# A change to a kernel

A Trainium2 kernel in raw Bass. Each change is traced through the code before it is run; then its result is given, and at the end why.

## The inputs

From the reference program:

~~~python
kernel_name = 'mk_flamingo_gated_d1_seqx_r8_0db9f5'
~~~

The reference program's inputs, by name, type and shape:

~~~text
x: float32 [32, 64, 512]
ctx_4096: float32 [32, 64, 512]
g_xattn: float32 [1]
g_ffn: float32 [1]
L0_xattn_Wq: float32 [512, 4096]
L0_xattn_Wk: float32 [512, 512]
L0_xattn_Wv: float32 [512, 512]
L0_xattn_Wo: float32 [4096, 512]
L0_ffn_router_w: float32 [512, 16]
L0_ffn_router_b: float32 [16]
L0_ffn_router_bias: float32 [16]
L0_ffn_ew1: float32 [16, 512, 128]
L0_ffn_eb1: float32 [16, 128]
L0_ffn_ew2: float32 [16, 512, 128]
L0_ffn_eb2: float32 [16, 128]
L0_ffn_ew3: float32 [16, 128, 512]
L0_ffn_eb3: float32 [16, 512]
L0_ffn_sw1: float32 [512, 256]
L0_ffn_sb1: float32 [256]
L0_ffn_sw2: float32 [512, 256]
L0_ffn_sb2: float32 [256]
L0_ffn_sw3: float32 [256, 512]
L0_ffn_sb3: float32 [512]
~~~

## The kernel

This version passes the check below. Parts that the changes do not touch are left out, as marked.

~~~python
from contextlib import ExitStack
import numpy as np
import concourse.bass as bass
import concourse.mybir as mybir
from concourse.alu_op_type import AluOpType as ALU
ACT = mybir.ActivationFunctionType
AX = mybir.AxisListType
F32 = mybir.dt.float32
F32R = mybir.dt.float32r
P = 128
BATCH = 32
SQ = 64
SC = 64
D = 512
# ... lines 15 to 18 left out
T = BATCH * SQ
TILES = T // P
OCTETS = T // 512
# ... lines 22 to 37 left out
    def sem(self, name):
        return self.stack.enter_context(self.nc.semaphore(name))
def f32(ap):
    return ap.bitcast(F32)
def first(i):
    return isinstance(i, int) and i == 0
# ... lines 44 to 47 left out
def stage_one(nc, a, common, scratch):
    y, ident, ones_r = common["y"], common["ident"], common["ones_r"]
    gain_attn, gain_ffn = common["gain_attn"], common["gain_ffn"]
    with ExitStack() as stack:
# ... lines 52 to 80 left out
        meanvar_made = b.sem("meanvar_made")
# ... lines 82 to 101 left out
        def _(sp):
# ... lines 103 to 107 left out
            for o in range(1, OCTETS):
                sp.wait_ge(x_in, 16 * o)
                sp.dma_start(y[:, 4 * o:4 * o + 4, :], x_v[o]).then_inc(x_in, 16)
            def octet(o, more):
                for u in range(UNITS):
# ... lines 113 to 118 left out
                    for bb in range(2):
                        batch = (i % 2) * 2 + bb
                        dst = scratch["v"][:, 2 * o + i // 2, src * 64:src * 64 + 64, batch]
# ... lines 122 to 124 left out
                for half in range(2):
                    for s, tok in enumerate((tok_hi, tok_lo)):
                        sp.dma_start(scratch["x"][2 * o + half, :, s],
                                     f32(tok[:, 1, :, 256 * half:256 * half + 256])).then_inc(x_stored, 16)
                for g in range(NKV):
                    sp.wait_ge(out_lo_made, JOBS * o + UNITS + 2 * g + 2)
                    sp.dma_start(scratch["k"][g, bass.ds(2 * o, 2)].rearrange("q p n -> p q n"),
                                 f32(k_out[g % 2][:]).rearrange("p q h b k -> p q (h b k)")
                                 ).then_inc(k_stored[g % 2], 16)
            with sp.Fori(0, OCTETS - 1) as o:
                octet(o, True)
            octet(OCTETS - 1, False)
            for i in range(2):
                sp.wait_ge(k_stored[i], 16 * OCTETS * NKV // 2)
                sp.wait_ge(v_stored[i], 16 * OCTETS * UNITS)
            sp.wait_ge(x_stored, 16 * 4 * OCTETS)
# ... lines 141 to 152 left out
        def _(act):
            def std_of(lo, hi):
                act.wait_ge(meanvar_made, hi)
                act.activation(std[:, lo:hi], mean_var[:, lo:hi, 1], ACT.Sqrt, bias=eps[:]).then_inc(std_made, 1)
# ... lines 157 to 161 left out
            std_of(0, 4)
# ... lines 163 to 165 left out
            def octet(o):
# ... lines 167 to 184 left out
                if first(o):
                    std_of(4, TILES)
# ... lines 187 to 196 left out
            with act.Fori(1, OCTETS) as o:
                octet(o)
        @block.vector
        def _(dve):
            def stats_of(lo, hi):
                for n in range(lo, hi):
                    dve.bn_stats(stats[:, n, :], y[:, n, :]).then_inc(stats_made, 1)
                for n in range(lo, hi):
                    dve.wait_ge(stats_made, n + 1)
                    dve.bn_aggr(mean_var[:, n, :], stats[:, n, :]).then_inc(meanvar_made, 1)
            def rstd_of(lo, hi, count):
                dve.wait_ge(std_made, count)
                dve.reciprocal(rstd[:, lo:hi], std[:, lo:hi]).then_inc(rstd_made, 1)
            dve.wait_ge(x_in, 16)
            stats_of(0, 4)
            rstd_of(0, 4, 1)
            dve.wait_ge(rstd_made, 1)
            def normalise(o, i):
                if not (first(o) and i < 2):
                    dve.wait_ge(transposed, UNITS * o + 2 * i - 2)
                n = 4 * o + i
                n = slice(n, n + 1) if first(o) else bass.ds(n, 1)
                dve.tensor_scalar(normed[i % 2][:], y[:, n, :].squeeze(1), mean_var[:, n, 0],
                                  rstd[:, n], ALU.subtract, ALU.mult).then_inc(normed_made, 1)
            def octet(o):
# ... lines 222 to 231 left out
                normalise(o, 0)
                normalise(o, 1)
# ... lines 234 to 237 left out
                for u in range(1, UNITS):
                    tok_low(u)
                    if u in (1, 3):
                        normalise(o, 2 + u // 2)
                    v_low(u - 1)
                    if first(o) and u < 7:
                        if u % 2:
                            dve.wait_ge(x_in, 16 * (u // 2 + 2))
                        stats_of(2 + 2 * u, 4 + 2 * u)
# ... lines 247 to 250 left out
                if first(o):
                    rstd_of(4, TILES, 2)
# ... lines 253 to 265 left out
            with dve.Fori(1, OCTETS) as o:
                octet(o)
        @block.tensor
        def _(pe):
# ... lines 270 to 314 left out
            with pe.Fori(1, OCTETS) as o:
# ... lines 316 to 327 left out
class Step:
    def __init__(self, t, j):
        self.t, self.j = t, j
        self.m = 8 * t + j
        plain = isinstance(t, int)
# ... lines 333 to 341 left out
    def at_least(self, m):
        return not isinstance(self.t, int) or self.m >= m
def stage_two(nc, a, common, scratch):
    y, ones_r, gain = common["y"], common["ones_r"], common["gain_attn"]
    with ExitStack() as stack:
# ... lines 347 to 351 left out
        w_raw = [b.sb(f"w_raw{i}", [P, 1024]) for i in range(2)]
# ... lines 353 to 389 left out
        shifted = b.sem("shifted")
        exp_made = b.sem("exp_made")
        p_lo_made = b.sem("p_lo_made")
        summed = b.sem("summed")
        sums_read = b.sem("sums_read")
        rsums_made = b.sem("rsums_made")
        rsum_rows_made = b.sem("rsum_rows_made")
        weighted = b.sem("weighted")
        o_made = b.sem("o_made")
        o_hi_made = b.sem("o_hi_made")
        o_lo_made = b.sem("o_lo_made")
        halves = b.sem("halves")
        added = b.sem("added")
        wq_v = a["L0_xattn_Wq"].rearrange("(c p) (g n) -> g p c n", p=P, g=NKV)
        wo_v = a["L0_xattn_Wo"].rearrange("(g h d) n -> g d h n", g=NKV, h=HG)
        PIECES = 8
        def piece_raw(i):
            shape = dict(c=C) if i < 4 else dict(c=2)
# ... lines 408 to 414 stand in the diff
                return [4, 5] if j == 3 else [6, 7]
            return []
        PER_OCTET = scratch["slots_x"].shape[0] // (STEPS // 8 * P)
        slots_v = scratch["slots_x"].rearrange("(t i p) d -> t p i d", i=PER_OCTET, p=P)
        block = stack.enter_context(nc.Block())
        @block.sync
        def _(sp):
            def load_piece(g, i):
                if not (first(g) and i < 2):
                    sp.wait_ge(w_lo_made, PIECES * g + i - 1)
                src = wq_v[g, :, :, 256 * i:256 * i + 256] if i < 4 else wo_v[g, :, 2 * i - 8:2 * i - 6, :]
                sp.dma_start(piece_raw(i), src).then_inc(raw_in[i % 2], 16)
            def load_xt(quad_in_head, parity):
                sp.dma_start(f32(xt[parity][:]), scratch["x"][quad_in_head]).then_inc(xt_in[parity], 16)
            def load_kt(g, quad_in_head, parity):
                sp.dma_start(f32(kt[parity][:]).rearrange("p h b k -> p (h b k)"),
# ... lines 431 to 442 stand in the diff
                    q = 2 * t + half
                    if isinstance(t, int) and q == QUADS * NKV - 1:
                        break
                    wraps = isinstance(o, int) and o == 3 and half == 1
                    next_quad = 0 if wraps else 2 * o + half + 1
                    head = g - 1 if isinstance(o, int) and o == 3 and not wraps else g
                    after = (2 * o + half + 2) % 8 if isinstance(o, int) else 2 * o + half + 2
                    if not (isinstance(t, int) and q + 2 >= QUADS * NKV):
                        sp.wait_ge(queries, 4 * q + 4)
                        load_xt(after, half)
                    if not first(q):
                        sp.wait_ge(scored, 4 * q)
                    load_kt(head, next_quad, 1 - half)
                    if not first(q):
                        sp.wait_ge(weighted, 4 * q)
                    load_vt(head, next_quad, 1 - half)
                    if half == 0 and isinstance(o, int) and o == 3 and not isinstance(t, int):
                        for i in range(4):
                            load_piece(g, i)
                    if half == 1 and isinstance(o, int) and o == 3 and not isinstance(t, int):
                        load_piece(g, 4)
                        load_piece(g, 5)
                    if half == 0 and isinstance(o, int) and o == 0 and not isinstance(t, int):
# ... lines 466 to 473 left out
        def _(pool):
            def step(m, parity):
                pool.wait_ge(scores_copied, m + 1)
                if not (isinstance(m, int) and m < 2):
# ... lines 478 to 490 left out
        def _(act):
            def split_piece(g, i):
                act.wait_ge(raw_in[i % 2], 16 * (4 * g + i // 2 + 1))
                if not first(g):
                    if i < 4:
                        act.wait_ge(queries, 32 * g - 4 + i + 1)
                    else:
                        act.wait_ge(halves, 32 * g - 1 + (i - 4) // 2)
                act.activation(piece_of(wq_hi, wo_hi, i), piece_raw(i), ACT.Copy).then_inc(w_hi_made, 1)
            def query_hi(quad, quad_parity, p):
                act.wait_ge(queries, 4 * quad + p + 1)
                if p == 0 and not (isinstance(quad, int) and quad < 2):
# ... lines 503 to 506 left out
            def step(s, o, g):
                m, j = s.m, s.j
                if s.exp:
                    r = (j + 1) % 2
                    act.wait_ge(shifted, m)
                    if s.at_least(3):
                        act.wait_ge(weighted, m - 2)
                    act.activation(p_hi[r][:], s_sb[r][:], ACT.Exp, scale=SCALE)
                    act.activation(s_sb[r][:], s_sb[r][:], ACT.Exp, scale=SCALE).then_inc(exp_made, 1)
                if s.scores:
                    act.wait_ge(scored, m + 1)
                    if s.at_least(2):
                        act.wait_ge(p_lo_made, m - 1)
                    act.activation(s_sb[j % 2][:], ps_s[j % 2][:], ACT.Copy).then_inc(scores_copied, 1)
                if s.pv:
                    act.wait_ge(o_made, m - 1)
                    if j % 2 == 0 and s.at_least(6):
                        act.wait_ge(halves, m - 4)
                    token = slice(64 * (j % 2), 64 * (j % 2) + 64)
                    act.activation(o_hi[1 - s.pair_parity][:, :, token], o_sb[:],
# ... lines 527 to 539 stand in the diff
        @block.vector
        def _(dve):
            def split_piece(g, i):
                dve.wait_ge(w_hi_made, PIECES * g + i + 1)
                dve.tensor_tensor(piece_of(wq_lo, wo_lo, i), piece_raw(i), f32(piece_of(wq_hi, wo_hi, i)),
                                  ALU.subtract).then_inc(w_lo_made, 1)
            def query_lo(quad, quad_parity, p):
                dve.wait_ge(q_hi_made, 4 * quad + p + 1)
                dve.tensor_tensor(q_lo[quad_parity][:, 2 * p:2 * p + 2, :],
                                  ps_q[p % 2][:].rearrange("p (h t) -> p h t", h=2),
                                  f32(q_hi[quad_parity][:, 2 * p:2 * p + 2, :]),
                                  ALU.subtract).then_inc(q_lo_made, 1)
            def add_pair(s, tile):
                dve.wait_ge(halves, s.m - 4)
                dve.scalar_tensor_tensor(out=y[:, tile, :], in0=ps_y[:], scalar=gain[:], in1=y[:, tile, :],
                                         op0=ALU.mult, op1=ALU.add).then_inc(added, 1)
            def step(s, o, g):
                m, j = s.m, s.j
                if s.add:
                    tile = 4 * o - 3 + j // 2
                    add_pair(s, tile % TILES if isinstance(tile, int) else tile)
# ... lines 561 to 565 left out
                    dve.wait_ge(summed, m - 1)
                    dve.tensor_reduce(sums[:], ps_sum[:].rearrange("p (k c) -> p k c", c=32), AX.X, ALU.max,
                                      apply_transpose=True).then_inc(sums_read, 1)
                    dve.wait_ge(sums_read, m - 1)
                    dve.reciprocal(rsums[:], sums[:]).then_inc(rsums_made, 1)
                    dve.wait_ge(rsums_made, m - 1)
                    dve.transpose(rsum_rows[:], rsums[:].unsqueeze(2).to_broadcast([P, 16, 32])
                                  ).then_inc(rsum_rows_made, 1)
                if s.exp:
                    dve.wait_ge(exp_made, m)
                    dve.tensor_tensor(p_lo[r][:], s_sb[r][:], f32(p_hi[r][:]), ALU.subtract).then_inc(p_lo_made, 1)
                if s.pv:
                    dve.wait_ge(rsum_rows_made, m - 1)
                    dve.wait_ge(weighted, m - 1)
                    dve.tensor_tensor(o_sb[:].rearrange("p h t -> p (h t)"), ps_o[j % 2][:], rsum_rows[:],
                                      ALU.mult).then_inc(o_made, 1)
                    dve.wait_ge(o_hi_made, m - 1)
                    token = slice(64 * (j % 2), 64 * (j % 2) + 64)
                    dve.tensor_tensor(o_lo[1 - s.pair_parity][:, :, token], o_sb[:],
# ... lines 585 to 597 stand in the diff
            add_pair(Step(16, 4), TILES - 1)
        @block.tensor
        def _(pe):
            def project_queries(quad, quad_parity, p):
                for h in range(2):
                    for c in range(C):
                        n = slice((2 * p + h) * DH, (2 * p + h + 1) * DH)
                        last = three_pass(pe, ps_q[p % 2][:, 256 * h:256 * h + 256], wq_hi[:, c, n], wq_lo[:, c, n],
                                          xt[quad_parity][:, 0, c, :], xt[quad_parity][:, 1, c, :],
                                          c == 0, c == C - 1)
                last.then_inc(queries, 1)
            def step(s, o, g):
                t, m, j = s.t, s.m, s.j
                last_octet = isinstance(o, int) and o == 3
                if s.pv:
                    batch, r = (j + 2) % 4, j % 2
                    quad_parity = ((j + 6) // 4) % 2
                    if batch == 0:
                        pe.wait_ge(vt_in[quad_parity], 16 * (t + 1))
# ... lines 617 to 638 left out
                if s.query:
# ... lines 640 to 642 left out
                    if last_octet and j >= 4:
                        pe.wait_ge(w_lo_made, PIECES * g + p + 1)
                    pe.wait_ge(q_lo_made, 4 * s.quad + p - 1)
                    project_queries(s.quad, quad_parity, p)
                if s.out:
# ... lines 648 to 652 left out
                    if isinstance(o, int) and o == 0 and j in (4, 5) and not (isinstance(t, int) and t == 16):
                        pe.wait_ge(w_lo_made, PIECES * g + 6 + 2 * half)
# ... lines 655 to 667 left out
SLOT = 256
SLOTS = (2 * T + E * (SLOT - 1)) // SLOT
ROOM = -(-SLOTS // 2) * 2
class SharedHalf:
    def __init__(self, b, half, ps_up, ps_down, y, moe):
        self.half, self.ps_up, self.ps_down, self.y, self.moe = half, ps_up, ps_down, y, moe
        work = b.sb(f"s_work{half}", [P, 4, 512])
        self.w_raw = work[:, 0:3]
# ... lines 676 to 690 left out
        self.y_added = b.sem(f"s_y_added{half}")
    def load(self, sp, a):
        n = slice(INTER * self.half, INTER * self.half + INTER)
        for i, name in enumerate(("L0_ffn_sw1", "L0_ffn_sw2")):
            sp.dma_start(self.w_raw[:, i].rearrange("p (c n) -> p c n", c=C),
                         a[name][:, n].rearrange("(c p) n -> p c n", p=P)).then_inc(self.raw_in, 16)
        sp.dma_start(self.w_raw[:, 2], a["L0_ffn_sw3"][n, :]).then_inc(self.raw_in, 16)
    def act_split(self, act):
        act.wait_ge(self.raw_in, 48)
        act.activation(self.w_hi[:], self.w_raw, ACT.Copy).then_inc(self.w_hi_made, 1)
# ... lines 701 to 704 left out
            act.wait_ge(self.h_made, o - 1)
        act.activation(self.silu[r], self.ps_up[2 * r][:], ACT.Silu,
                       bias=self.moe["shared_bias"][:, 0, self.half:self.half + 1]).then_inc(self.silu_made, 1)
        act.wait_ge(self.h_made, o + 1)
        if o >= 2:
            act.wait_ge(self.down_done, 4 * o - 4)
        act.activation(self.h_hi[r][:], self.h_sb[r], ACT.Copy).then_inc(self.h_hi_made, 1)
    def dve_split(self, dve):
        dve.wait_ge(self.w_hi_made, 1)
        dve.tensor_tensor(self.w_lo[:], self.w_raw, f32(self.w_hi[:]), ALU.subtract).then_inc(self.w_lo_made, 1)
    def dve_h(self, dve, o):
        r = o % 2
        if o >= 2:
            dve.wait_ge(self.h_lo_made, o - 1)
        dve.wait_ge(self.silu_made, o + 1)
        dve.scalar_tensor_tensor(out=self.h_sb[r], in0=self.ps_up[2 * r + 1][:],
                                 scalar=self.moe["shared_bias"][:, 1, self.half:self.half + 1],
                                 in1=self.silu[r], op0=ALU.add, op1=ALU.mult).then_inc(self.h_made, 1)
# ... lines 723 to 732 stand in the diff
        r = o % 2
        if o == 0:
            pe.wait_ge(self.w_lo_made, 1)
        if o >= 2:
            pe.wait_ge(self.h_made, o - 1)
        tokens = slice(512 * o, 512 * o + 512)
        for k in range(2):
            for c in range(C):
                n = slice(INTER * c, INTER * c + INTER)
                last = three_pass(pe, self.ps_up[2 * r + k][:], self.w_hi[:, k, n], self.w_lo[:, k, n],
                                  self.moe["x_hi"][:, c, tokens], self.moe["x_lo"][:, c, tokens],
                                  c == 0, c == C - 1)
        last.then_inc(self.up_done, 1)
    def pe_down(self, pe, o):
        r = o % 2
        pe.wait_ge(self.h_lo_made, o + 1)
        for i in range(4):
            if o:
                pe.wait_ge(self.y_added, 4 * o - 4 + i + 1)
# ... lines 752 to 754 left out
def stage_three(nc, a, common, scratch, out):
    with ExitStack() as stack:
# ... lines 757 to 766 left out
        route(nc, a, common, scratch, moe)
        experts(nc, a, common, scratch, moe, out)
def route(nc, a, common, scratch, moe):
    y, ident, gain, ones_r = common["y"], common["ident"], common["gain_ffn"], common["ones_r"]
    x_hi, x_lo = moe["x_hi"], moe["x_lo"]
    with ExitStack() as stack:
# ... lines 773 to 802 left out
        before = b.sb("before", [P, E, E])
# ... lines 804 to 834 left out
        shared = SharedHalf(b, 0, banks[0:4], banks[4:8], y, moe)
# ... lines 836 to 838 left out
        meanvar_made = b.sem("meanvar3_made")
# ... lines 840 to 882 left out
        def _(sp):
            for dst, src in small:
                sp.dma_start(dst, src).then_inc(small_in, 16)
            shared.load(sp, a)
        @block.gpsimd
        def _(pool):
# ... lines 889 to 900 left out
                               pattern=[[1, P]], channel_multiplier=-1).then_inc(consts_made, 1)
            pool.affine_select(out=before[:], in_=before[:], compare_op=ALU.is_gt, fill=0.0, base=0,
                               pattern=[[1, E], [-1, E]], channel_multiplier=0).then_inc(consts_made, 1)
            pool.wait_ge(rows_made, 1)
            for n in range(TILES):
                for i in range(2):
                    pool.indirect_dma_start(
                        out=scratch["slots_x"],
                        out_offset=bass.IndirectOffsetOnAxis(ap=moe["rows"][:, i, n:n + 1], axis=0),
                        in_=normed[:, n, :], in_offset=None).then_inc(scattered, 16)
            pool.wait_ge(scattered, 16 * 2 * TILES)
        @block.scalar
        def _(act):
            act.wait_ge(small_in, SMALL)
            for hi, _, raw in splits:
                act.activation(hi[:], raw[:], ACT.Copy).then_inc(small_hi_made, 1)
            act.wait_ge(consts_made, 9)
            act.activation(earlier_r[:], earlier[:], ACT.Copy).then_inc(small_hi_made, 1)
# ... lines 919 to 934 stand in the diff
            shared.act_job(act, 0)
            for i in range(4):
                act.wait_ge(gates_turned, i + 1)
                if i >= 2:
                    act.wait_ge(b3_done, 4 * (i - 1))
                act.activation(gates_hi[i % 2][:], ps_g[i % 2][0:E + 1, :], ACT.Copy).then_inc(gates_hi_made, 1)
            for o in range(1, OCTETS):
                shared.act_job(act, o)
        @block.vector
        def _(dve):
            def stats_of(lo, hi):
                for n in range(lo, hi):
                    dve.bn_stats(stats[:, n, :], y[:, n, :]).then_inc(stats_made, 1)
                for n in range(lo, hi):
                    dve.wait_ge(stats_made, n + 1)
                    dve.bn_aggr(mean_var[:, n, :], stats[:, n, :]).then_inc(meanvar_made, 1)
            def normalise(n):
                dve.tensor_scalar(normed[:, n, :], y[:, n, :], mean_var[:, n, 0:1], rstd[:, n:n + 1],
                                  ALU.subtract, ALU.mult).then_inc(normed_made, 1)
            def x_low(n):
                dve.wait_ge(x_hi_made, n + 1)
                tokens = slice(n * P, (n + 1) * P)
                dve.tensor_tensor(x_lo[:, :, tokens], ps_t[n % 2], f32(x_hi[:, :, tokens]),
                                  ALU.subtract).then_inc(x_lo_made, 1)
            stats_of(0, 4)
            dve.wait_ge(bias_turned, 1)
            dve.tensor_copy(moe["shared_bias"][:].rearrange("p i s -> p (i s)"),
                            ps_bias[:, 0:4]).then_inc(bias_copied, 1)
# ... lines 963 to 983 stand in the diff
                count[0] += 1
                ins.then_inc(routed, 1)
                dve.wait_ge(routed, count[0])
            def spread(v, width):
                return v.unsqueeze(2).to_broadcast([P, v.shape[1], width])
            def along(v, steps=TILES):
                return v.unsqueeze(1).to_broadcast([P, steps, v.shape[1]])
            def by_group(v):
                return v[:].rearrange("p n (g k) -> p (n g) k", g=GROUPS)
            def group_spread(v):
                return v[:].rearrange("p n g -> p (n g)").unsqueeze(2).to_broadcast([P, TILES * GROUPS, E // GROUPS])
            def take_best(i):
                link(dve.tensor_reduce(row[:], masked[:], AX.X, ALU.max))
                link(dve.tensor_tensor(marks[:], masked[:], spread(row[:], E), ALU.is_equal))
                link(dve.tensor_tensor(marks[:], marks[:], along(order[:]), ALU.mult))
                link(dve.tensor_reduce(row[:], marks[:], AX.X, ALU.max))
                link(dve.tensor_tensor(chosen[i][:], marks[:], spread(row[:], E), ALU.is_equal))
            dve.wait_ge(logits_turned, OCTETS)
# ... lines 1002 to 1026 left out
            link(dve.tensor_scalar(scores[:], scores[:], gain[:], None, ALU.mult))
# ... lines 1028 to 1033 left out
            dve.tensor_scalar(gates[:, :, E:E + 1], row[:].unsqueeze(2), gain[:], None, ALU.mult).then_inc(gates_made, 1)
            shared.dve_h(dve, 0)
# ... lines 1036 to 1076 left out
            for o in range(1, OCTETS):
                shared.dve_h(dve, o)
                shared.dve_add(dve, o - 1, gain)
            shared.dve_add(dve, OCTETS - 1, gain)
        @block.tensor
        def _(pe):
# ... lines 1083 to 1085 left out
            def octet_logits(o):
                pe.wait_ge(x_lo_made, 4 * o + 4)
                if o:
                    pe.wait_ge(logits_t_copied, o)
                tokens = slice(512 * o, 512 * o + 512)
                for c in range(C):
                    last = three_pass(pe, ps_l, rw_hi[:, c, :], rw_lo[:, c, :], x_hi[:, c, tokens],
                                      x_lo[:, c, tokens], c == 0, c == C - 1)
                last.then_inc(logits_t_done, 1)
            def turn_logits(o):
                pe.wait_ge(logits_t_copied, o + 1)
                for n in range(4 * o, 4 * o + 4):
                    last = pe.transpose(ps_turn[:, n * E:(n + 1) * E], logits_t[:, o % 2, (n % 4) * P:(n % 4 + 1) * P],
                                        ident[0:E, 0:E])
                last.then_inc(logits_turned, 1)
            for n in range(TILES):
                pe.wait_ge(normed_made, n + 1)
                if n >= 2:
                    pe.wait_ge(x_lo_made, n - 1)
                for c in range(C):
# ... lines 1106 to 1114 stand in the diff
            pe.wait_ge(small_hi_made, len(splits) + 1)
            masks = mask[:].rearrange("p n e -> p (n e)")
            pe.matmul(ps_rank[:, 0:TILES * E], earlier_r[:], masks, start=True, stop=True)
            pe.matmul(ps_rank[:, TILES * E:2 * TILES * E], ones_r[:], masks, start=True, stop=True).then_inc(ranked, 1)
            shared.pe_up(pe, 1)
            def turn_gates(i):
                for n in range(4 * i, 4 * i + 4):
                    last = pe.transpose(ps_g[i % 2][0:E + 1, (n % 4) * P:(n % 4 + 1) * P], gates[:, n, :], ident[:])
                last.then_inc(gates_turned, 1)
            pe.wait_ge(gates_made, 2)
            turn_gates(0)
            turn_gates(1)
            pe.wait_ge(hot_made, 1)
            pe.wait_ge(small_lo_made, len(splits))
            pe.wait_ge(bias_copied, 1)
            for i in range(2):
                slots = ps_bias[:, ROOM * i:ROOM * i + ROOM]
                pe.matmul(slots, bias_rows_hi[i][:], slot_hot[:], start=True, stop=False)
                last = pe.matmul(slots, bias_rows_lo[i][:], slot_hot[:], start=False, stop=True)
# ... lines 1134 to 1146 left out
            for o in range(OCTETS):
                shared.pe_down(pe, o)
                if o + 2 < OCTETS:
                    shared.pe_up(pe, o + 2)
def experts(nc, a, common, scratch, moe, out):
    y, ident, gain = common["y"], common["ident"], common["gain_ffn"]
    with ExitStack() as stack:
        b = Buffers(nc, stack)
        w_raw = [b.sb(f"w3_raw{i}", [P, 3, 512]) for i in range(2)]
# ... lines 1156 to 1158 left out
        rows_in = [b.sb(f"rows_in{i}", [P, 2, D]) for i in range(2)]
# ... lines 1160 to 1165 left out
        y_out = [b.sb(f"y_out{i}", [P, 2, D]) for i in range(2)]
        banks = [b.ps(f"bank3_{i}", [P, 512]) for i in range(8)]
        ps_t = [bank[:].rearrange("p (c t) -> p c t", c=C) for bank in banks[0:2]]
        ps_up = [bank[:].rearrange("p (k t) -> p k t", k=2) for bank in banks[2:4]]
        ps_down = banks[4:8]
        shared = SharedHalf(b, 1, banks[0:4], banks[4:8], y, moe)
        x_in = [b.sem(f"slot_x_in{i}") for i in range(2)]
        w_in = [b.sem(f"slot_w_in{i}") for i in range(2)]
        turned = b.sem("slot_turned")
        xs_hi_made = b.sem("xs_hi_made")
        xs_lo_made = b.sem("xs_lo_made")
        w_up_hi_made = b.sem("w_up_hi_made")
        w_up_lo_made = b.sem("w_up_lo_made")
        w_down_hi_made = b.sem("w_down_hi_made")
        w_down_lo_made = b.sem("w_down_lo_made")
        up_done = b.sem("up_done")
        silu_made = b.sem("silu_made")
        h_made = b.sem("h_made")
        h_hi_made = b.sem("h_hi_made")
        h_lo_made = b.sem("h_lo_made")
# ... lines 1186 to 1197 stand in the diff
        def over_slots(eng, slot):
            for s in range(4):
                slot(s, s % 2)
            with eng.Fori(2, LAST // 2 - 1) as k:
                slot(2 * k, 0)
                slot(2 * k + 1, 1)
            for s in range(LAST // 2 * 2 - 2, SLOTS):
                slot(s, s % 2)
        block = stack.enter_context(nc.Block())
        @block.sync
        def _(sp):
            def load_x(s, r):
                if late(s, 2):
                    sp.wait_ge(turned, 2 * s - 2)
                sp.dma_start(rows_in[r][:], slots_x[s]).then_inc(x_in[r], 16)
            def load_w(s, r):
                if late(s, 2):
                    sp.wait_ge(w_up_lo_made, s - 1)
                    sp.wait_ge(w_down_lo_made, s - 1)
                column = slice(s, s + 1) if isinstance(s, int) else bass.ds(s, 1)
                e = sp.value_load(moe["slot_expert"][0:1, column], min_val=0, max_val=E - 1)
                for i, name in enumerate(("L0_ffn_ew1", "L0_ffn_ew2")):
                    sp.dma_start(w_raw[r][:, i].rearrange("p (c n) -> p c n", c=C),
                                 a[name][e].rearrange("(c p) n -> p c n", p=P)).then_inc(w_in[r], 16)
                sp.dma_start(w_raw[r][:, 2], a["L0_ffn_ew3"][e]).then_inc(w_in[r], 16)
            def slot(s, r):
                load_x(s, r)
                load_w(s, r)
                if late(s, 4):
                    store(s - 4, r)
            def store(s, r):
                sp.wait_ge(y_out_made, 2 * s + 2)
                sp.dma_start(slots_y[s], y_out[r][:]).then_inc(y_stored[r], 16)
            shared.load(sp, a)
# ... lines 1232 to 1254 stand in the diff
                for half in range(2):
                    act.wait_ge(turned, 2 * s + half + 1)
                    if late(s, 2):
                        act.wait_ge(up_done, s - 1)
                    act.activation(xs_hi[r][:, :, P * half:P * half + P], ps_t[half], ACT.Copy).then_inc(xs_hi_made, 1)
            def w_up_high(s, r):
                act.wait_ge(w_in[r], 24 * (s - r) + 48)
                if late(s, 2):
                    act.wait_ge(up_done, s - 1)
                act.activation(w_hi[r][:, 0:2], w_raw[r][:, 0:2], ACT.Copy).then_inc(w_up_hi_made, 1)
            def w_down_high(s, r):
                if late(s, 2):
                    act.wait_ge(down_done, 2 * s - 2)
                act.activation(w_hi[r][:, 2], w_raw[r][:, 2], ACT.Copy).then_inc(w_down_hi_made, 1)
            def evacuate(s, r):
                for half in range(2):
                    act.wait_ge(down_done, 2 * s + half + 1)
                    if late(s, 2):
                        act.wait_ge(y_stored[r], 8 * (s - r))
                    act.activation(y_out[r][:, half], ps_down[2 * r + half][:], ACT.Copy).then_inc(y_out_made, 1)
            def slot(s, r):
                if not (isinstance(s, int) and s == LAST):
# ... lines 1277 to 1288 left out
                if not (isinstance(s, int) and s == LAST):
                    w_down_high(s + 1, 1 - r)
            shared.act_split(act)
# ... lines 1292 to 1296 left out
            for o in range(OCTETS):
                shared.act_job(act, o)
        @block.vector
        def _(dve):
# ... lines 1301 to 1306 left out
            def w_up_low(s, r):
                dve.wait_ge(w_up_hi_made, s + 1)
                dve.tensor_tensor(w_lo[r][:, 0:2], w_raw[r][:, 0:2], f32(w_hi[r][:, 0:2]), ALU.subtract)
                column = slice(s, s + 1) if isinstance(s, int) else bass.ds(s, 1)
                dve.tensor_copy(biases[r][:], moe["slot_bias"][:, :, column].rearrange("p i a -> p (i a)")
                                ).then_inc(w_up_lo_made, 1)
            def w_down_low(s, r):
                dve.wait_ge(w_down_hi_made, s + 1)
                dve.tensor_tensor(w_lo[r][:, 2], w_raw[r][:, 2], f32(w_hi[r][:, 2]), ALU.subtract
                                  ).then_inc(w_down_lo_made, 1)
            def slot(s, r):
                if not (isinstance(s, int) and s == LAST):
                    xs_low(s + 1, 1 - r)
                    w_up_low(s + 1, 1 - r)
                if late(s, 2):
                    dve.wait_ge(h_lo_made, s - 1)
                dve.wait_ge(silu_made, s + 1)
                dve.scalar_tensor_tensor(out=h_sb[r][:], in0=ps_up[r][:, 1], scalar=biases[r][:, 1:2], in1=silu[r][:],
                                         op0=ALU.add, op1=ALU.mult).then_inc(h_made, 1)
                dve.wait_ge(h_hi_made, s + 1)
                dve.tensor_tensor(h_lo[r][:], h_sb[r][:], f32(h_hi[r][:]), ALU.subtract).then_inc(h_lo_made, 1)
                if not (isinstance(s, int) and s == LAST):
                    w_down_low(s + 1, 1 - r)
# ... lines 1330 to 1339 stand in the diff
            xs_low(0, 0)
# ... lines 1341 to 1355 stand in the diff
                for half in range(2):
                    if half == 0:
                        pe.wait_ge(x_in[r], 8 * (s - r) + 16)
                    if late(s, 1):
                        pe.wait_ge(xs_lo_made, 2 * s + half - 1)
                    for c in range(C):
                        last = pe.transpose(ps_t[half][:, c, :], rows_in[r][:, half, c * P:(c + 1) * P], ident[:])
                    last.then_inc(turned, 1)
            def up(s, r):
                pe.wait_ge(w_up_lo_made, s + 1)
                pe.wait_ge(xs_lo_made, 2 * s + 2)
                if late(s, 2):
                    pe.wait_ge(h_made, s - 1)
                for k in range(2):
                    for c in range(C):
                        n = slice(INTER * c, INTER * c + INTER)
                        last = three_pass(pe, ps_up[r][:, k], w_hi[r][:, k, n], w_lo[r][:, k, n],
                                          xs_hi[r][:, c, :], xs_lo[r][:, c, :], c == 0, c == C - 1)
# ... lines 1374 to 1383 left out
            def slot(s, r):
                if not (isinstance(s, int) and s == LAST):
# ... lines 1386 to 1393 left out
            shared.pe_up(pe, 0)
            shared.pe_up(pe, 1)
            pe.wait_ge(y_out_made, 2 * SLOTS)
            for o in range(OCTETS):
                shared.pe_down(pe, o)
                if o + 2 < OCTETS:
                    shared.pe_up(pe, o + 2)
# ... lines 1401 to 1404 left out
def program(nc, a, out):
    scratch = {
        "x": nc.dram_tensor("x_scratch", (QUADS, P, 2, C, 256), F32, kind="Internal").ap(),
        "k": nc.dram_tensor("k_scratch", (NKV, QUADS, P, 2 * QB * KEYS), F32, kind="Internal").ap(),
        "v": nc.dram_tensor("v_scratch", (NKV, QUADS, KEYS, QB, 2, DH), F32, kind="Internal").ap(),
        "slots_x": nc.dram_tensor("slots_x", (ROOM * SLOT, D), F32, kind="Internal").ap(),
        "slots_y": nc.dram_tensor("slots_y", (SLOTS * SLOT, D), F32, kind="Internal").ap(),
    }
    with ExitStack() as stack:
# ... lines 1414 to 1421 left out
        stage_one(nc, a, common, scratch)
        stage_two(nc, a, common, scratch)
        stage_three(nc, a, common, scratch, out)
# ... lines 1425 to 1438 left out
~~~

## The check

Each version is built for the chip and then run in the instruction-level simulator with its race detector on. The run must end, and the outputs must be finite and agree with the reference within bounds. A version can fail by a data race, a semaphore race, a deadlock, NaN or inf, wrong values, a read of memory that it has not written, or a refusal by the build. The simulator fills memory that was never written with NaN and refuses most reads of bytes that still belong to an earlier tile.

## Change 1, to the kernel above

~~~diff
--- before.py
+++ after.py
@@ -408,7 +408,9 @@
             return w_raw[i % 2][:].rearrange("p (c n) -> p c n", **shape)
         def piece_of(w_q, w_o, i):
             return w_q[:, :, 256 * i:256 * i + 256] if i < 4 else w_o[:, 2 * i - 8:2 * i - 6, :]
-        def splits_at(o, j):
+        def splits_at(t, o, j):
+            if isinstance(t, int):
+                return [4 + j] if t == 0 and j < 4 else []
             if isinstance(o, int) and o == 3 and 1 <= j <= 4:
                 return [j - 1]
             if isinstance(o, int) and o == 0 and j in (3, 4):
@@ -431,12 +433,13 @@
                              scratch["k"][g, quad_in_head]).then_inc(kt_in[parity], 16)
             def load_vt(g, quad_in_head, parity):
                 sp.dma_start(f32(vt[parity][:]), scratch["v"][g, quad_in_head]).then_inc(vt_in[parity], 16)
-            load_xt(0, 0)
             for i in range(PIECES):
                 load_piece(0, i)
-                if i == 4:
+                if i == 0:
+                    load_xt(0, 0)
+                if i == 3:
+                    load_kt(0, 0, 0)
                     load_xt(1, 1)
-                    load_kt(0, 0, 0)
                     load_vt(0, 0, 0)
             def octet(t, o, g):
                 for half in range(2):
@@ -527,13 +530,13 @@
                                    ACT.Copy).then_inc(o_hi_made, 1)
                 if s.query:
                     query_hi(s.quad, (1 + j // 4) % 2, j % 4)
-                for i in splits_at(o, j) if not isinstance(s.t, int) else []:
+                for i in splits_at(s.t, o, j):
                     split_piece(g, i)
+            split_piece(0, 0)
             for i in range(4):
-                split_piece(0, i)
+                if i < 3:
+                    split_piece(0, i + 1)
                 query_hi(0, 0, i)
-            for i in range(4, PIECES):
-                split_piece(0, i)
             over_octets(act, lambda t, o, g: [step(Step(t, j), o, g) for j in range(8)])
             for j in range(4):
                 step(Step(16, j), 0, NKV)
@@ -585,13 +588,13 @@
                                       f32(o_hi[1 - s.pair_parity][:, :, token]), ALU.subtract).then_inc(o_lo_made, 1)
                 if s.query:
                     query_lo(s.quad, (1 + j // 4) % 2, j % 4)
-                for i in splits_at(o, j) if not isinstance(s.t, int) else []:
+                for i in splits_at(s.t, o, j):
                     split_piece(g, i)
+            split_piece(0, 0)
             for i in range(4):
-                split_piece(0, i)
+                if i < 3:
+                    split_piece(0, i + 1)
                 query_lo(0, 0, i)
-            for i in range(4, PIECES):
-                split_piece(0, i)
             over_octets(dve, lambda t, o, g: [step(Step(t, j), o, g) for j in range(8)])
             for j in range(4):
                 step(Step(16, j), 0, NKV)
@@ -723,10 +726,12 @@
         dve.wait_ge(self.h_hi_made, o + 1)
         dve.tensor_tensor(self.h_lo[r][:], self.h_sb[r], f32(self.h_hi[r][:]),
                           ALU.subtract).then_inc(self.h_lo_made, 1)
-    def dve_add(self, dve, o, gain):
+    def dve_add(self, dve, o, gain, combined=None):
         for i in range(4):
             dve.wait_ge(self.down_done, 4 * o + i + 1)
             n = 4 * o + i
+            if combined is not None:
+                dve.wait_ge(combined, 2 * n + 2)
             dve.scalar_tensor_tensor(out=self.y[:, n, :], in0=self.ps_down[i][:], scalar=gain[:],
                                      in1=self.y[:, n, :], op0=ALU.mult, op1=ALU.add).then_inc(self.y_added, 1)
     def pe_up(self, pe, o):
@@ -919,16 +924,24 @@
             def x_high(n):
                 act.wait_ge(transposed, n + 1)
                 act.activation(x_hi[:, :, n * P:(n + 1) * P], ps_t[n % 2], ACT.Copy).then_inc(x_hi_made, 1)
-            for o in range(OCTETS):
+            def std_of(o):
+                act.wait_ge(meanvar_made, 4 * o + 4)
                 tiles = slice(4 * o, 4 * o + 4)
-                act.wait_ge(meanvar_made, 4 * o + 4)
                 act.activation(std[:, tiles], mean_var[:, tiles, 1], ACT.Sqrt, bias=eps[:]).then_inc(std_made, 1)
-                for n in range(4 * o, 4 * o + 4):
-                    x_high(n)
+            def copy_logits(o):
                 act.wait_ge(logits_t_done, o + 1)
                 if o >= 2:
                     act.wait_ge(logits_turned, o - 1)
                 act.activation(logits_t[:, o % 2], ps_l, ACT.Identity, bias=rb[:]).then_inc(logits_t_copied, 1)
+            std_of(0)
+            std_of(1)
+            for n in range(TILES):
+                x_high(n)
+                if n % 4 == 1 and n > 4:
+                    copy_logits(n // 4 - 1)
+                if n % 4 == 2 and n // 4 + 2 < OCTETS:
+                    std_of(n // 4 + 2)
+            copy_logits(OCTETS - 1)
             shared.act_split(act)
             act.wait_ge(logits_shifted, 1)
             act.activation(probs[:], marks[:], ACT.Exp).then_inc(exp_made, 1)
@@ -963,21 +976,23 @@
             for i, (hi, lo, raw) in enumerate(splits):
                 dve.wait_ge(small_hi_made, i + 1)
                 dve.tensor_tensor(lo[:], raw[:], f32(hi[:]), ALU.subtract).then_inc(small_lo_made, 1)
-            for o in range(OCTETS):
+            def rstd_of(o):
                 tiles = slice(4 * o, 4 * o + 4)
                 dve.wait_ge(std_made, o + 1)
                 dve.reciprocal(rstd[:, tiles], std[:, tiles]).then_inc(rstd_made, 1)
                 dve.wait_ge(rstd_made, o + 1)
-                normalise(4 * o)
-                normalise(4 * o + 1)
-                x_low(4 * o)
-                normalise(4 * o + 2)
-                x_low(4 * o + 1)
-                normalise(4 * o + 3)
-                x_low(4 * o + 2)
-                x_low(4 * o + 3)
-                if o + 1 < OCTETS:
-                    stats_of(4 * o + 4, 4 * o + 8)
+            rstd_of(0)
+            normalise(0)
+            normalise(1)
+            stats_of(4, 8)
+            for n in range(TILES):
+                if n % 4 == 1 and n // 4 + 1 < OCTETS:
+                    rstd_of(n // 4 + 1)
+                if n + 2 < TILES:
+                    normalise(n + 2)
+                x_low(n)
+                if n // 4 + 2 < OCTETS:
+                    stats_of(n + 8, n + 9)
             shared.dve_split(dve)
             count = [0]
             def link(ins):
@@ -1106,9 +1121,10 @@
                     last = pe.transpose(ps_t[n % 2][:, c, :], normed[:, n, c * P:(c + 1) * P], ident[:])
                 last.then_inc(transposed, 1)
                 if n % 4 == 1 and n > 4:
+                    octet_logits(n // 4 - 1)
+                if n % 4 == 3 and n > 4:
                     turn_logits(n // 4 - 1)
-                if n % 4 == 3:
-                    octet_logits(n // 4)
+            octet_logits(OCTETS - 1)
             turn_logits(OCTETS - 1)
             shared.pe_up(pe, 0)
             pe.wait_ge(mask_made, 1)
@@ -1186,12 +1202,14 @@
         down_done = b.sem("down_done")
         y_out_made = b.sem("y_out_made")
         y_stored = [b.sem(f"y_stored{i}") for i in range(2)]
-        gathered = [b.sem(f"gathered{i}") for i in range(4)]
+        row_bufs = [buf[:, i, :] for buf in y_out + rows_in + w_raw for i in range(2)]
+        ROWS = len(row_bufs)
+        gathered = [b.sem(f"gathered{i}") for i in range(ROWS)]
         combined = b.sem("combined")
         stored = b.sem("stored")
         slots_x = scratch["slots_x"].rearrange("(s h p) d -> s p h d", h=2, p=P)
         slots_y = scratch["slots_y"].rearrange("(s h p) d -> s p h d", h=2, p=P)
-        out_v = out.rearrange("b s d -> (b s) d").rearrange("(o i p) d -> o p i d", i=4, p=P)
+        out_v = out.rearrange("b s d -> (b s) d").rearrange("(o i p) d -> o p i d", i=2, p=P)
         LAST = SLOTS - 1
         def late(s, m):
             return not isinstance(s, int) or s >= m
@@ -1232,23 +1250,22 @@
             over_slots(sp, slot)
             for s in range(SLOTS - 4, SLOTS):
                 store(s, s % 2)
-            for o in range(OCTETS):
-                sp.wait_ge(combined, 8 * o + 8)
-                sp.wait_ge(shared.y_added, 4 * o + 4)
-                sp.dma_start(out_v[o], y[:, 4 * o:4 * o + 4, :]).then_inc(stored, 16)
-            sp.wait_ge(stored, 16 * OCTETS)
+            for n in range(0, TILES, 2):
+                sp.wait_ge(shared.y_added, n + 2)
+                sp.dma_start(out_v[n // 2], y[:, n:n + 2, :]).then_inc(stored, 16)
+            sp.wait_ge(stored, 16 * TILES // 2)
         @block.gpsimd
         def _(pool):
             pool.wait_ge(y_stored[0], 16 * (SLOTS - SLOTS // 2))
             pool.wait_ge(y_stored[1], 16 * (SLOTS // 2))
             for g in range(2 * TILES):
                 n, i = g // 2, g % 2
-                if g >= 4:
-                    pool.wait_ge(combined, g - 3)
+                if g >= ROWS:
+                    pool.wait_ge(combined, g - ROWS + 1)
                 pool.indirect_dma_start(
-                    out=y_out[g % 4 // 2][:, g % 2, :], out_offset=None, in_=scratch["slots_y"],
+                    out=row_bufs[g % ROWS], out_offset=None, in_=scratch["slots_y"],
                     in_offset=bass.IndirectOffsetOnAxis(ap=moe["rows"][:, i, n:n + 1], axis=0),
-                ).then_inc(gathered[g % 4], 16)
+                ).then_inc(gathered[g % ROWS], 16)
         @block.scalar
         def _(act):
             def xs_high(s, r):
@@ -1330,10 +1347,10 @@
             def combine(o):
                 for g in range(8 * o, 8 * o + 8):
                     n, i = g // 2, g % 2
-                    dve.wait_ge(gathered[g % 4], 16 * (g // 4 + 1))
+                    dve.wait_ge(gathered[g % ROWS], 16 * (g // ROWS + 1))
                     if i:
                         dve.wait_ge(combined, g)
-                    dve.scalar_tensor_tensor(out=y[:, n, :], in0=y_out[g % 4 // 2][:, g % 2, :],
+                    dve.scalar_tensor_tensor(out=y[:, n, :], in0=row_bufs[g % ROWS],
                                              scalar=moe["choice_gates"][:, i, n:n + 1], in1=y[:, n, :],
                                              op0=ALU.mult, op1=ALU.add).then_inc(combined, 1)
             shared.dve_split(dve)
@@ -1341,15 +1358,12 @@
             w_up_low(0, 0)
             w_down_low(0, 0)
             over_slots(dve, slot)
+            shared.dve_h(dve, 0)
             for o in range(OCTETS):
-                shared.dve_h(dve, o)
-                if o:
-                    shared.dve_add(dve, o - 1, gain)
-                    dve.wait_ge(shared.y_added, 4 * o)
-                    combine(o - 1)
-            shared.dve_add(dve, OCTETS - 1, gain)
-            dve.wait_ge(shared.y_added, 4 * OCTETS)
-            combine(OCTETS - 1)
+                if o + 1 < OCTETS:
+                    shared.dve_h(dve, o + 1)
+                combine(o)
+                shared.dve_add(dve, o, gain, combined)
         @block.tensor
         def _(pe):
             def turn(s, r):
~~~

### Trace

1. Hunks in diff order.
 - `splits_at` gains `t`; for an int `t` it gives `[4 + j]` at `t == 0`, `j < 4`. It touches `w_hi_made` and `w_lo_made`.
 - Sync prologue: `load_xt(0, 0)` moves after piece 0, and `load_kt`, `load_xt(1, 1)` and `load_vt` move after piece 3.
 - Scalar and vector in stage two: the splits of pieces 0 to 3 run one ahead of the query copies, and pieces 4 to 7 move into steps 0 to 3.
 - `dve_add`: optional wait on `combined`.
 - Route, scalar: `std_of`, `x_high` and `copy_logits` are interleaved (`meanvar_made`, `std_made`, `x_hi_made`).
 - Route, vector: `rstd_of`, `normalise`, `x_low` and `stats_of` are interleaved one tile at a time.
 - Route, tensor: `octet_logits` and `turn_logits` move later.
 - Experts: `row_bufs` of 12 rows, 12 `gathered` semaphores, `out_v` with `i=2`.
 - Experts, sync/gpsimd/vector: stores by two tiles, gathers over 12 rows, `combine` before `dve_add`.

2. Stage two prologue. Can a piece load block what step 0 needs? `load_piece(0, i)` waits `w_lo_made >= i - 1` for i >= 2. Piece 3 waits for 2, which vector reaches with `split_piece(0, 1)` before `query_lo(0, 0, 0)`. Then kt, xt(1) and vt are issued. Piece 4 waits for 3 and piece 5 for 4, both reached in the prologue. Piece 6 waits for 5, met by piece 4's split at step 0; piece 7 waits for 6, met at step 1. Steps 0 to 3 use quad 0, already on its way, so the chain advances. `w_hi_made` still counts in piece order 0..7 on both engines. The waits of `project_queries` in the prologue are left out, so nothing more is read from them.

3. Reading of wo by TensorE at t = 0: `pe.wait_ge(w_lo_made, PIECES * g + 6 + 2 * half)` stands for `o == 0` and j in (4, 5), after the splits at j = 0..3. Values 6 and 8 are reached by then. This place closes on that wait.

4. `dve_add` in route is called without `combined`, so it is unchanged there.

5. Route statistics, vector side. Before the loop: `stats_of(0, 4)` brings `meanvar_made` to 4; `rstd_of(0)` waits `std_made >= 1`; `normalise(0)`, `normalise(1)`; `stats_of(4, 8)` brings it to 8. In the loop each trip runs `normalise(n + 2)`, then `x_low(n)`, then `stats_of(n + 8, n + 9)` while n < 8. `x_low(n)` opens with `dve.wait_ge(x_hi_made, n + 1)`.

6. Route statistics, scalar side. `std_of(0)` waits `meanvar_made >= 4` and `std_of(1)` waits for 8; both are reached without any `x_high`. Then for each n: `x_high(n)`, and for `n % 4 == 2 and n // 4 + 2 < OCTETS`, `std_of(n // 4 + 2)`. At n = 2 this is `std_of(2)`, with `act.wait_ge(meanvar_made, 4 * o + 4)`, that is 12. `x_high(3)` follows it on the scalar queue.

7. Is 12 reachable before `x_high(3)` runs? By hand on vector:
 - n = 0: `normalise(2)`, `x_low(0)` needs `x_hi_made` 1, then `stats_of(8, 9)`: `meanvar_made` 9.
 - n = 1: `rstd_of(1)` needs `std_made` 2, available; `normalise(3)`; `x_low(1)` needs 2; `stats_of(9, 10)`: 10.
 - n = 2: `normalise(4)`, `x_low(2)` needs 3; `stats_of(10, 11)`: 11.
 - n = 3: `normalise(5)`, then `x_low(3)` needs `x_hi_made` 4.
 Tile 11's `bn_aggr`, which would give 12, comes after `x_low(3)` in the same trip.
 Scalar has issued `x_high(0)`, `x_high(1)`, `x_high(2)`, so `x_hi_made` stands at 3, and it waits in `std_of(2)` for 12 while `meanvar_made` is 11. Vector waits for `x_hi_made` 4. Each needs the other's later instruction.

8. Could another increment break the cycle? `meanvar3_made` rises in `bn_aggr` inside `stats_of`, and its calls ahead of the loop are the printed (0, 4) and (4, 8); the text from `stats_of` through the splits to the loop is printed whole. `x_hi_made` rises in `x_high`. The scalar and vector queues are strict FIFO by the Trainium skill's PSUM page, so neither engine passes its blocked instruction. OCTETS is 2048 / 512 = 4, so the branch for n = 2 is taken (2 < 4). The cycle holds on every schedule.

9. Route, tensor: at n = 5 `octet_logits(0)` waits `x_lo_made >= 4`. It would be stuck as well, since `x_low(3)` never runs, but it is a follower of the same cycle.

10. Experts gathers. `row_bufs` has 3 lists x 2 buffers x 2 rows = 12, each [P, 512]. Do `w_raw` and `rows_in` still have readers? Pool waits for all of `y_stored`, which follows `y_out_made`, `down_done` and hence the last slot's transposes, `w_up_lo_made` and `w_down_lo_made`. Reuse: gather 12 waits `combined >= 1`, which is combine 0; gather 31 waits 20, combine 19, its own row 31 % 12 = 7 = 19 % 12. `gathered[g % 12]` reaches 16, 32, 48 in step with `16 * (g // ROWS + 1)`.

11. Output: `dve_add` for tile n waits `combined >= 2n + 2`, and sync waits `y_added >= n + 2` before storing tiles n and n + 1. Eight stores give 128 = `16 * TILES // 2`. `pe_down(1)` waits on `y_added` from octet 0, which vector issues before `dve_h` of octet 2, so that order advances. Vector reads `y` after `combined`, so these accesses are ordered.

12. Weighing. The gathers into former weight buffers are ordered, and stage two's waits follow the moved splits. The certain fault is in route: scalar in `std_of(2)` holds at `meanvar_made` 11 of 12 and vector in `x_low(3)` at `x_hi_made` 3 of 4. No earlier fault was found in the printed lines of stage two. The run is expected to stop in stage three's routing, with the engines waiting on each other.

Verdict before the run: it deadlocks (chance of passing: 3 in 100).

### Result

The version deadlocked.

~~~text
DeadlockException: Deadlock detected!
simulate(): machine quiescent with 61 timeline(s) still parked — deadlock:
  core 0 I-6628: parked on SemWait { wait: SyncWait { sync_type: semaphore, id: 188, ant_name: Some("rows_made"), wait_mode: sem_ge_imm, wait_value: Some(1), wait_reg: None }, receive_overhead_ns: 8 }
  core 0 I-6744: parked on SemWait { wait: SyncWait { sync_type: semaphore, id: 169, ant_name: Some("meanvar3_made"), wait_mode: sem_ge_imm, wait_value: Some(12), wait_reg: None }, receive_overhead_ns: 8 }
  core 0 I-6881: parked on SemWait { wait: SyncWait { sync_type: semaphore, id: 174, ant_name: Some("x_hi_made"), wait_mode: sem_ge_imm, wait_value: Some(4), wait_reg: None }, receive_overhead_ns: 7 }
[cut]
~~~

## Trying a fix

Step 7 found it: `meanvar3_made` 12 is scalar's `std_of(2)`, `x_hi_made` 4 is vector's `x_low(3)`, and `rows_made` 1 is gpsimd's follower; the rest is cut. `std_of` must follow `x_high(3)`: the test becomes `n % 4 == 3`, curing n = 6 too.

~~~diff
--- before.py
+++ after.py
@@ -940,5 +940,5 @@
                 if n % 4 == 1 and n > 4:
                     copy_logits(n // 4 - 1)
-                if n % 4 == 2 and n // 4 + 2 < OCTETS:
+                if n % 4 == 3 and n // 4 + 2 < OCTETS:
                     std_of(n // 4 + 2)
             copy_logits(OCTETS - 1)
~~~

After `x_high(3)` and `x_high(7)`, vector can finish tiles 11 and 15, so the waits for 12 and 16 are met. `std_made` reaches 3 and 4 before `rstd_of` needs them at n = 5 and 9. The next `bn_aggr` after 12 follows `x_high(4)`, so that count is ordered. The risk is a fault further on, in the 12-row gathers or the reordered adds, which the run never reached; their printed waits hold. Chance of passing: 88 in 100.

The patched version passed the check.

The run confirms that moving `std_of` behind `x_high(3)` and `x_high(7)` cures the deadlock, and that none of the other hunks fails the check once routing completes. No run tested those hunks singly, and the patched version was not run on a chip. The patch keeps every part of the change and gives up only one tile of lead for `std_of(2)` and `std_of(3)`. The printed lines show no further place to mend.

## Why change 1 failed

A wait must not stand in an in-order queue ahead of the instruction that the other engine needs before it can raise the awaited count. The order comes from the code, and the Trainium skill's PSUM page makes the ScalarE and VectorE queues strict FIFO.

Before the change, `std_of`'s work came at an octet's start, after all four `x_high` of the previous octet. A chip would hang too, since both waits are unsatisfiable (not run).

The trace in hindsight. Step 7 decided it, with steps 6 and 8; the message shows the wanted values, while the 11 and 3 reached follow from the code.

Step 9 is false in where TensorE stops: "`octet_logits(0)` waits `x_lo_made >= 4`. It would be stuck". At n = 5 the loop first meets its own wait for `x_lo_made` n - 1 = 4, ahead of the transposes; `x_lo_made` is 3, so TensorE stops before reaching `octet_logits(0)`.

Step 2's "Steps 0 to 3 use quad 0" is false for the queries: `query_hi(s.quad, (1 + j // 4) % 2, j % 4)` has parity 1 for j < 4. That step also rested partly on left-out lines.

The patched version keeps the other hunks, so its pass supports the conclusions of steps 2, 3, 10 and 11 in the simulator.

To carry over. When a loop over two engines is interleaved per tile, compute for each new wait which trip of the other engine raises the needed count. Then check that nothing which that engine must pass before it raises the count waits, directly or through a third engine, for something queued behind the wait.
